# A change to a kernel

A Trainium2 kernel in raw Bass. Each change is traced through the code before it is run; then its result is given, and at the end why.

## The inputs

The reference program's inputs, by name, type and shape:

~~~text
L0_attn_x: float32 [4, 1024, 128]
L0_attn_qkv_w: float32 [384, 128]
L0_attn_qkv_b: float32 [384]
L0_attn_out_w: float32 [128, 128]
L0_attn_out_b: float32 [128]
L0_ffn_ws1: float32 [128, 128]
L0_ffn_bs1: float32 [128]
L0_ffn_ws2: float32 [128, 128]
L0_ffn_bs2: float32 [128]
L0_ffn_We1: float32 [31, 128, 128]
L0_ffn_Be1: float32 [31, 128]
L0_ffn_We2: float32 [31, 128, 128]
L0_ffn_Be2: float32 [31, 128]
L0_ffn_Wr: float32 [128, 31]
L0_ffn_br: float32 [31]
~~~

## The kernel

This version passes the check below. Parts that the changes do not touch are left out, as marked.

~~~python
from contextlib import ExitStack
import concourse.bass as bass
from concourse import mybir
F32 = mybir.dt.float32
BF16 = mybir.dt.bfloat16
I32 = mybir.dt.int32
U32 = mybir.dt.uint32
ALU = mybir.AluOpType
ACT = mybir.ActivationFunctionType
AXX = mybir.AxisListType.X
P = 128
LN_EPS = 1e-5
FEATURE_EPS = 1e-6
DEN_EPS = 1e-6
RSQRT_SEED = 0x5F3759DF
def macaron_kernel(nc, x_in, qkv_w, qkv_b, out_w, out_b, ws1, bs1, ws2, bs2,
                   we1, be1, we2, be2, wr, br, out):
    BATCH, SEQ, D = x_in.shape
    E, _, F = we1.shape
    TOPK = 3
    HEADS, HD = 16, D // 16
    HA = HD + 1
    TILES = BATCH * SEQ // P
    GROUPS = 2
    GT = TILES // GROUPS
    BT = SEQ // P
    QUADS = GT // 4
    PAIRS = GT * P * TOPK
    SLOT_TILES = PAIRS // P - 1 + E
    CH = 3
    CHUNKS = SLOT_TILES // CH
    RING = 4
    RP = 32
    W_COLS = 2 * F + 1
    assert D == P and F == P and SLOT_TILES % CH == 0 and (CHUNKS - 2) % RING == 0
    HEAD_CUTS = [(0, 6), (6, 11), (11, 16)]
    x_tok = x_in.rearrange("b (t p) d -> p (b t) d", p=P)
    out_tok = out.rearrange("b (t p) d -> p (b t) d", p=P)
    def scratch(name):
        rows = [nc.dram_tensor(f"{name}{g}", [SLOT_TILES * P, D], F32, kind="Internal").ap() for g in range(GROUPS)]
        return rows, [r.rearrange("(c u p) d -> p c u d", u=CH, p=P) for r in rows]
    xs_rows, xs_chunks = scratch("xs_rows")
    ys_rows, ys_chunks = scratch("ys_rows")
    with ExitStack() as ctx:
        def sb(name, shape, dt=F32):
            return ctx.enter_context(nc.sbuf_tensor(name, shape, dt))
        def sem(name):
            return ctx.enter_context(nc.semaphore(name))
        bank = [ctx.enter_context(nc.psum_tensor(f"bank{i}", [P, 512], F32)) for i in range(8)]
        experts = sb("experts", [P, E, W_COLS])
        be1_rows = sb("be1_rows", [E, F])
        be2_aug = sb("be2_aug", [P, 4, D])
        wr_sb = sb("wr_sb", [P, E])
        br_all = sb("br_all", [P, E])
        ws1_sb = sb("ws1_sb", [P, F])
        ws2_sb = sb("ws2_sb", [P, D])
        bs1_col = sb("bs1_col", [P, 1])
        attn_wT = sb("attn_wT", [P, 4, D])
        bias_parts = sb("bias_parts", [1, 3, 4 * D], BF16)
        bias3 = sb("bias3", [3, 4 * D], BF16)
        ident = sb("ident", [P, P])
        tri = sb("tri", [P, P])
        before = sb("before", [P, P], BF16)
# ... lines 64 to 68 left out
        xn = sb("xn", [P, TILES, D])
        xnT = sb("xnT", [P, GT * P])
        sharedT = sb("sharedT", [P, GT * P])
        def norm_buffers(name, n):
            return [sb(f"{name}_stats", [P, n, 6])] + [
                sb(f"{name}_{what}", [P, n], I32 if what == "bits" else F32)
                for what in ("mean", "var", "rstd", "a", "b", "bits", "bits_value", "shift")]
# ... lines 76 to 87 left out
        one_hot = sb("one_hot", [P, GT, TOPK, E], BF16)
        hot_slots = sb("hot_slots", [P, GT, TOPK, E])
# ... lines 90 to 92 left out
        gatesT = sb("gatesT", [P, QUADS, P])
# ... lines 94 to 98 left out
        run_base = sb("run_base", [P, E])
        zero_row = sb("zero_row", [P, E])
        slot_of = sb("slot_of", [P, GT, E])
        slot_f = sb("slot_f", [P, GT, TOPK])
        slots = sb("slots", [P, TILES, TOPK], U32)
# ... lines 104 to 109 left out
        bias_row = y_flat[0:1, 4 * D:8 * D]
        bias_part = y_flat[0:1, 8 * D:12 * D]
# ... lines 112 to 122 left out
        kv = w_ring[:].rearrange("p r u w -> p (r u w)")[:, 0:2 * HEADS * HA * HD].rearrange(
            "p (b h e d) -> p b h e d", b=2, e=HA, d=HD)
        weighed = hot_slots[:].rearrange("p t k e -> p (t k e)")[:, 0:HEADS * HA * HD].rearrange(
            "p (h e d) -> p h e d", e=HA, d=HD)
# ... lines 127 to 136 left out
        bias_split = sem("bias_split")
# ... lines 138 to 142 left out
        dve_step = sem("dve_step")
# ... lines 144 to 155 left out
        slots_ready = sem("slots_ready")
        tile_expert_ready = sem("tile_expert_ready")
        expert_row_done = sem("expert_row_done")
        shared_h_done = sem("shared_h_done")
        sharedT_ready = sem("sharedT_ready")
# ... lines 161 to 163 left out
        shared_out_read = sem("shared_out_read")
        router_done = sem("router_done")
        xs_scattered = [sem(f"xs_scattered{g}") for g in range(GROUPS)]
# ... lines 167 to 183 left out
        features_ready = sem("features_ready")
        kv_ready = sem("kv_ready")
        kv_ready_pool = sem("kv_ready_pool")
        sums_done = sem("sums_done")
        sums_read = sem("sums_read")
# ... lines 189 to 191 left out
        q_o_transposed = sem("q_o_transposed")
# ... lines 193 to 199 left out
        N_ROUTER_W = 6 + 8
        N_ATTN_W = 4
        N_EXPERT_W = 3
        def stored_before(c):
            return [(c - r + RING - 1) // RING for r in range(RING)]
        def chunk_steps(eng, q, step):
            first = q * CHUNKS
            for c in range(2):
                step(first + c, 0, c == 0, False)
            loops = (CHUNKS - 2) // RING - 1
            with eng.Fori(0, loops) as i:
                for c in range(RING):
                    step(first + 2 + c, i, False, False)
            for c in range(2 + RING * loops, CHUNKS):
                step(first + c, 0, False, c == CHUNKS - 1)
        def of_chunk(chunks, c, i):
            if isinstance(i, int):
                return chunks[:, c + RING * i, :, :]
            return chunks[:, bass.ds(i * RING + c, 1), :, :].rearrange("p c u d -> p (c u) d")
        def wait_chunks(eng, semaphore, n, i, each=1):
            if isinstance(i, int):
                if n + RING * i > 0:
                    eng.wait_ge(semaphore, each * (n + RING * i))
            else:
                eng.wait_ge(semaphore, i * (RING * each) + each * n)
        DVE_OUTERS = 6
        def outer(eng, n):
            eng.wait_ge(features_ready, n + 1)
            if n >= 2:
                eng.wait_ge(sums_done, n - 1)
            k = qk[:, n % 2, D:2 * D].rearrange("p (h d) -> p h d", h=HEADS)
            eng.tensor_tensor(kv[:, n % 2, :, :, :], k.unsqueeze(2).broadcast_to([P, HEADS, HA, HD]),
                              v_aug[:, n % 2, :, :].unsqueeze(3).broadcast_to([P, HEADS, HA, HD]), ALU.mult
                              ).then_inc(kv_ready if n % GT < DVE_OUTERS else kv_ready_pool, 1)
        def wait_outer(eng, n):
            g, t = n // GT, n % GT
            if t < DVE_OUTERS:
                eng.wait_ge(kv_ready, g * DVE_OUTERS + t + 1)
            else:
                eng.wait_ge(kv_ready_pool, g * (GT - DVE_OUTERS) + t - DVE_OUTERS + 1)
        block = ctx.enter_context(nc.Block())
        @block.sync
        def _(sp):
            def load(dst, src, done):
                sp.dma_start(dst, src).then_inc(done, 16)
            def zero_slots(g):
                sp.dma_start(xs_rows[g].rearrange("(t p) d -> p t d", p=P),
                             zeros.unsqueeze(1).broadcast_to([P, SLOT_TILES, D])).then_inc(slots_zeroed[g], 16)
            load(x[:, 0:GT, :], x_tok[:, 0:GT, :], x_loaded[0])
            load(wr_sb[:], wr, router_w_loaded)
# ... lines 250 to 266 left out
            zero_slots(1)
            sp.wait_ge(bias_split, 1)
            load(bias3[:], bias_parts[:], bias_loaded)
            def load_slots(q):
                g = q % GROUPS
                sp.wait_ge(xs_scattered[g], 16 * GT * TOPK * (q // GROUPS + 1))
                def load_chunk(C, i):
                    wait_chunks(sp, xs_transposed, C - RING + 1, i)
                    sp.dma_start(xs_in[:, C % RING, :, :], of_chunk(xs_chunks[g], C - q * CHUNKS, i)
                                 ).then_inc(xs_loaded[C % RING], 16)
                def step(C, i, head, tail):
                    if head:
                        load_chunk(C, i)
                        load_chunk(C + 1, i)
                    if C + 2 < (q + 1) * CHUNKS:
                        load_chunk(C + 2, i)
# ... lines 283 to 290 left out
        def _(pool):
            pool.memset(be2_aug[:], 0.0).then_inc(zeros_made, 1)
            pool.memset(zeros, 0.0).then_inc(zeros_made, 1)
            made = [0]
            def link(ins):
                made[0] += 1
                ins.then_inc(pool_step, 1)
                pool.wait_ge(pool_step, made[0])
            pool.memset(ident[:], 0.0)
            pool.memset(tri[:], 1.0)
# ... lines 301 to 314 left out
            link(pool.affine_select(out=head_mask[:], in_=head_mask[:], compare_op=ALU.is_ge, fill=0.0, base=0,
                                    pattern=[[-HD, HEADS], [0, HA]], channel_multiplier=1))
            pool.affine_select(out=head_mask[:], in_=head_mask[:], compare_op=ALU.is_ge, fill=0.0, base=HD - 1,
                               pattern=[[HD, HEADS], [0, HA]], channel_multiplier=-1).then_inc(consts_made, 1)
            def scatter(q):
                g = q % GROUPS
                pool.wait_ge(slots_zeroed[g], 16)
                pool.wait_ge(slots_ready, q + 1)
                for t in range(g * GT, (g + 1) * GT):
                    for k in range(TOPK):
                        pool.indirect_dma_start(xs_rows[g], bass.IndirectOffsetOnAxis(slots[:, t, k:k + 1], 0),
                                                xn[:, t, :], None).then_inc(xs_scattered[g], 16)
            def gather(q):
                g = q % GROUPS
                for r, n in enumerate(stored_before((q + 1) * CHUNKS)):
                    pool.wait_ge(ys_stored[r], 16 * n)
                for j in range(QUADS):
                    n = q * QUADS + j
                    if n >= 2:
                        pool.wait_ge(y_gathered[n % 2], 16 * 4 * TOPK * (n // 2))
                    for t in range(g * GT + 4 * j, g * GT + 4 * j + 4):
                        for k in range(TOPK):
                            pool.indirect_dma_start(y_tok[:, t, k, :], None, ys_rows[g],
                                                    bass.IndirectOffsetOnAxis(slots[:, t, k:k + 1], 0)
                                                    ).then_inc(y_gathered[n % 2], 16)
# ... lines 340 to 350 left out
        def _(act):
            def copy(dst, src):
                return act.activation(dst, src, ACT.Copy)
            act.wait_ge(w_transposed, 1)
            copy(attn_wT[:], bank[2][:].rearrange("p (c d) -> p c d", c=4)).then_inc(consts_made, 1)
            def route(q):
                g = q % GROUPS
                act.wait_ge(group_norm_ready, q + 1)
                if q >= GROUPS:
                    act.wait_ge(xs_scattered[g], 16 * GT * TOPK * (q // GROUPS))
                for j in range(1, QUADS, 2):
                    for t in range(4 * j, 4 * j + 4):
                        ins = act.activation(xn[:, g * GT + t, :], x[:, g * GT + t, :], ACT.Identity,
                                             bias=group_norm[8][:, t:t + 1], scale=group_norm[3][:, t:t + 1])
                    ins.then_inc(xn_ready_act, 1)
                for j in range(QUADS):
                    act.wait_ge(xn_transposed, q * QUADS + j + 1)
                    copy(xnT[:, 512 * j:512 * j + 512], bank[j % 2][:]).then_inc(xnT_ready, 1)
                act.wait_ge(exp_asked, q + 1)
                act.activation(probs[:, :, 0:E], logits[:, :, 0:E], ACT.Exp).then_inc(exp_done, 1)
                for j in range(QUADS):
                    act.wait_ge(shared_h_done, q * QUADS + j + 1)
                    act.activation(sharedT[:, 512 * j:512 * j + 512], bank[2 + j % 2][:], ACT.Gelu,
                                   bias=bs1_col[:]).then_inc(sharedT_ready, 1)
                act.wait_ge(gates_transposed, q + 1)
                copy(gatesT[:].rearrange("p j t -> p (j t)"), bank[0][:]).then_inc(gatesT_ready, 1)
            def run_experts(q):
                g = q % GROUPS
                def store(C, i):
                    wait_chunks(act, ys_ready, C + 1, i)
                    act.dma_start(of_chunk(ys_chunks[g], C - q * CHUNKS, i), ys_out[:, C % RING, :, :]
                                  ).then_inc(ys_stored[C % RING], 16)
                def results(C, i):
                    wait_chunks(act, y_done, C + 1, i)
                    if C >= RING:
                        act.wait_ge(ys_stored[C % RING], 16 * (C // RING) + (i * 16 if not isinstance(i, int) else 0))
                    elif not isinstance(i, int):
                        act.wait_ge(ys_stored[C % RING], i * 16)
                    copy(ys_out[:, C % RING, :, :].rearrange("p u d -> p (u d)"),
                                    bank[4 + C % 2][:, 0:CH * P]).then_inc(ys_ready, 1)
                def step(C, i, head, tail):
                    wait_chunks(act, h_done, C + 1, i)
                    wait_chunks(act, y_done, C - 1, i)
                    for u in range(CH):
                        ins = act.activation(hT[:, C % 2, u * P:(u + 1) * P], bank[2 + C % 2][:, u * P:(u + 1) * P],
                                             ACT.Gelu, bias=w_ring[:, C % RING, u, 2 * F:2 * F + 1])
                    ins.then_inc(hT_ready, 1)
                    if not head:
                        results(C - 1, i)
                    if C - q * CHUNKS >= 2:
                        store(C - 2, i)
                    if tail:
                        store(C - 1, i)
                        results(C, i)
                        store(C, i)
                chunk_steps(act, q, step)
            def attend(g):
                first = g * GT
                def normed(j):
                    n = g * QUADS + j
                    act.wait_ge(norm_ready, n + 1)
                    if n >= 1:
                        act.wait_ge(xa_transposed, n)
                    for i in range(4):
                        ins = act.activation(xa[:, i, :], x[:, first + 4 * j + i, :], ACT.Identity,
                                             bias=shift4[:, i:i + 1], scale=rstd4[:, i:i + 1])
                    ins.then_inc(xa_ready, 1)
                def turned(j):
                    n = g * QUADS + j
                    act.wait_ge(xa_transposed, n + 1)
                    copy(xaT[:, n % 2, :], bank[0][:]).then_inc(xaT_ready, 1)
                def features(t):
                    n = first + t
                    act.wait_ge(qkv_done, n + 1)
                    if n >= 2:
                        act.wait_ge(sums_read, n - 1)
                        act.wait_ge(state_done, n - 1)
                    act.activation(qk_relu[:], bank[1][:, 0:2 * D], ACT.Relu).then_inc(relu_done, 1)
                    copy(v_aug[:, n % 2, :, 0:HD],
                         bank[1][:, 2 * D:3 * D].rearrange("p (h e) -> p h e", h=HEADS))
                    act.wait_ge(relu_done, n + 1)
                    act.activation(qk[:, n % 2, :], qk_relu[:], ACT.Copy, bias=FEATURE_EPS
                                   ).then_inc(features_ready, 1)
                def transposed(t):
                    n = g * (GT + 1) + t
                    act.wait_ge(q_o_transposed, n + 1)
                    lo, hi = (0, 1) if t == 0 else (1, 2) if t == GT else (0, 2)
                    copy(q_oT[:, lo:hi, :], bank[7][:, lo * P:hi * P].rearrange("p (c t) -> p c t", t=P)
                         ).then_inc(q_oT_ready, 1)
                def attended(t):
                    act.wait_ge(projected, first + t + 1)
                    copy(x[:, first + t, :], bank[7][:, 2 * P:3 * P]).then_inc(x_attended, 1)
# ... lines 443 to 468 left out
        def _(pe):
# ... lines 470 to 476 left out
            def route(q):
                g = q % GROUPS
                for j in range(QUADS):
                    pe.wait_ge(xn_ready_act if j % 2 else xn_ready, q * QUADS // 2 + j // 2 + 1)
                    if q * QUADS + j >= 2:
                        pe.wait_ge(xnT_ready, q * QUADS + j - 1)
                    for i in range(4):
                        ins = pe.transpose(bank[j % 2][:, i * P:(i + 1) * P], xn[:, g * GT + 4 * j + i, :], ident[:])
                    ins.then_inc(xn_transposed, 1)
                for t in range(GT):
                    if t % 4 == 0:
                        pe.wait_ge(xnT_ready, q * QUADS + t // 4 + 1)
                    ins = pe.matmul(bank[6][:, t * RP:t * RP + E], xnT[:, t * P:(t + 1) * P], wr_sb[:],
                                    start=True, stop=True)
                ins.then_inc(logits_done, 1)
                if q == 0:
                    pe.wait_ge(consts_made, 3)
                for j in range(QUADS):
                    if q * QUADS + j >= 2:
                        pe.wait_ge(sharedT_ready, q * QUADS + j - 1)
                    pe.matmul(bank[2 + j % 2][:], ws1_sb[:], xnT[:, 512 * j:512 * j + 512],
                              start=True, stop=True).then_inc(shared_h_done, 1)
                pe.wait_ge(chosen_ready, q + 1)
                for t in range(GT):
                    ins = pe.matmul(bank[6][:, 0:E], ones[:], chosen[:, t, :], start=t == 0, stop=t == GT - 1)
                ins.then_inc(counts_done, 1)
                pe.matmul(bank[7][:, 0:GT * E], before[:], chosen[:].rearrange("p t e -> p (t e)"),
                          start=True, stop=False, skip_group_check=True)
                for s in range(1, GT):
                    ins = pe.matmul(bank[7][:, s * E:GT * E], ones[:], chosen[:, 0:GT - s, :].rearrange("p t e -> p (t e)"),
                              start=False, stop=s == GT - 1, skip_group_check=True)
                ins.then_inc(ranks_done, 1)
                pe.wait_ge(gates_ready, q + 1)
                for j in range(QUADS):
                    ins = pe.transpose(bank[0][:, j * P:(j + 1) * P],
                                       gates[:, 4 * j:4 * j + 4, :].rearrange("p t e -> p (t e)"), ident[:])
                ins.then_inc(gates_transposed, 1)
                pe.wait_ge(tile_expert_ready, q + 1)
                pe.matmul(bank[6][0:1, P:2 * P], tile_expert[:], ident[:], start=True, stop=True
                          ).then_inc(expert_row_done, 1)
                pe.wait_ge(gatesT_ready, q + 1)
                for j in range(QUADS):
                    pe.wait_ge(sharedT_ready, q * QUADS + j + 1)
                    if q * QUADS + j >= 2:
                        pe.wait_ge(shared_out_read, q * QUADS + j - 1)
                    for i in range(4):
                        o = bank[4 + j % 2][:, i * P:(i + 1) * P]
                        t = 4 * j + i
                        pe.matmul(o, sharedT[:, t * P:(t + 1) * P], ws2_sb[:], start=True, stop=False)
                        ins = pe.matmul(o, gatesT[:, j, :], be2_aug[:, i, :],
                                        start=False, stop=True)
                    ins.then_inc(shared_out_done, 1)
            def run_experts(q):
                pe.wait_ge(router_done, 2 * (q // 2 + 1))
                def transposes(C, i):
                    r = C % RING
                    pe.wait_ge(xs_loaded[r], 16 * (C // RING + 1) + (i * 16 if not isinstance(i, int) else 0))
                    wait_chunks(pe, xsT_ready, C - 1, i)
                    for u in range(CH):
                        ins = pe.transpose(bank[C % 2][:, u * P:(u + 1) * P], xs_in[:, r, u, :], ident[:])
                    ins.then_inc(xs_transposed, 1)
                def down(C, i):
                    wait_chunks(pe, hT_ready, C + 1, i)
                    wait_chunks(pe, ys_ready, C - 1, i)
                    for u in range(CH):
                        ins = pe.matmul(bank[4 + C % 2][:, u * P:(u + 1) * P], hT[:, C % 2, u * P:(u + 1) * P],
                                        w_ring[:, C % RING, u, F:2 * F], start=True, stop=True)
                    ins.then_inc(y_done, 1)
                def step(C, i, head, tail):
                    if head:
                        transposes(C, i)
                    if not tail:
                        transposes(C + 1, i)
                    wait_chunks(pe, xsT_ready, C + 1, i)
                    wait_chunks(pe, weights_copied, C + 1, i)
                    wait_chunks(pe, hT_ready, C - 1, i)
                    for u in range(CH):
                        ins = pe.matmul(bank[2 + C % 2][:, u * P:(u + 1) * P], w_ring[:, C % RING, u, 0:F],
                                        xsT[:, C % 2, u * P:(u + 1) * P], start=True, stop=True)
                    ins.then_inc(h_done, 1)
                    if not head:
                        down(C - 1, i)
                    if tail:
                        down(C, i)
                chunk_steps(pe, q, step)
            def attend(g):
                first = g * GT
                burst0 = g * (GT + 1)
                def quad(j):
                    n = g * QUADS + j
                    pe.wait_ge(xa_ready, n + 1)
                    if n >= 1:
                        pe.wait_ge(xaT_ready, n)
                    for i in range(4):
                        ins = pe.transpose(bank[0][:, i * P:(i + 1) * P], xa[:, i, :], ident[:])
                    ins.then_inc(xa_transposed, 1)
                def project(t):
                    n = first + t
                    if t % 4 == 0:
                        pe.wait_ge(xaT_ready, n // 4 + 1)
                    if n >= 1:
                        pe.wait_ge(features_ready, n)
                    o = bank[1][:, 0:3 * D]
                    pe.matmul(o, xaT[:, (n // 4) % 2, (t % 4) * P:(t % 4 + 1) * P],
                              attn_wT[:, 0:3, :].rearrange("p c d -> p (c d)"), start=True, stop=False)
                    pe.matmul(o, ones[0:3, :], bias3[:, 0:3 * D], start=False, stop=True).then_inc(qkv_done, 1)
                def running_sums(t):
                    n = first + t
                    wait_outer(pe, n)
                    if n >= 1:
                        pe.wait_ge(sums_read, n)
                    for c, (a, b) in enumerate(HEAD_CUTS):
                        ins = pe.matmul(bank[2 + c][:, 0:(b - a) * HA * HD], tri[:],
                                        kv[:, n % 2, a:b, :, :].rearrange("p h e d -> p (h e d)"),
                                        start=True, stop=True)
                    ins.then_inc(sums_done, 1)
                    if n >= 1:
                        pe.wait_ge(state_ready, n - n // BT)
                    pe.matmul(bank[5][:, 0:HEADS * HA], qk[:, n % 2, D:2 * D],
                              v_aug[:, n % 2, :, :].rearrange("p h e -> p (h e)"), start=t % BT == 0,
                              stop=True, skip_group_check=True).then_inc(state_done, 1)
                def burst(t):
                    n = burst0 + t
                    if t > 0:
                        pe.wait_ge(attn_o_ready, first + t)
                    if n >= 1:
                        pe.wait_ge(x_attended, first + max(t - 1, 0))
                        pe.wait_ge(q_oT_ready, n)
                    if t < GT:
                        pe.wait_ge(features_ready, first + t + 1)
                        ins = pe.transpose(bank[7][:, 0:P], qk[:, (first + t) % 2, 0:D], ident[:])
                    if t > 0:
                        ins = pe.transpose(bank[7][:, P:2 * P], attn_o[:], ident[:])
                    ins.then_inc(q_o_transposed, 1)
                    pe.wait_ge(q_oT_ready, n + 1)
                    if t % BT and t < GT:
                        done = (first + t) - (first + t) // BT
                        pe.wait_ge(state_ready, done)
                        if done > 1:
                            pe.wait_ge(carried_read, done - 1)
                        pe.matmul(bank[6][:, 0:HEADS * HA], q_oT[:, 0, :], state[:], start=True, stop=True
                                  ).then_inc(carried_done, 1)
                    if t > 0:
                        o = bank[7][:, 2 * P:3 * P]
                        pe.matmul(o, q_oT[:, 1, :], attn_wT[:, 3, :], start=True, stop=False)
                        pe.matmul(o, ones[0:3, :], bias3[:, 3 * D:4 * D], start=False, stop=False)
                        pe.matmul(o, ident[:], x[:, first + t - 1, :], start=False, stop=True).then_inc(projected, 1)
                pe.wait_ge(bias_loaded, 16)
                quad(0)
                project(0)
                burst(0)
                project(1)
                running_sums(0)
                project(2)
                for t in range(GT):
                    if t % 4 == 1 and t + 3 < GT:
                        quad(t // 4 + 1)
                    if t + 1 < GT:
                        running_sums(t + 1)
                    burst(t + 1)
                    if t + 3 < GT:
                        project(t + 3)
            for layer in range(2):
                if layer == 0:
                    route(0)
                    route(1)
                run_experts(2 * layer)
                run_experts(2 * layer + 1)
# ... lines 645 to 649 left out
        def _(dve):
            steps = [0]
            def link(ins):
                steps[0] += 1
                ins.then_inc(dve_step, 1)
                dve.wait_ge(dve_step, steps[0])
            NORM_STAGES = 17
# ... lines 657 to 691 left out
            def norm_stats(q):
                for k in range(NORM_STAGES):
                    ins = norm_stage(k, (q % GROUPS) * GT, GT, group_norm)
                    if k == NORM_STAGES - 1:
                        ins.then_inc(group_norm_ready, 1)
                        dve.wait_ge(group_norm_ready, q + 1)
                    else:
                        link(ins)
            def over_tiles(a):
                return a.unsqueeze(1).broadcast_to([P, GT, E])
            def group_stats(q):
                g = q % GROUPS
                if q < GROUPS:
                    dve.wait_ge(x_loaded[g], 16)
                else:
                    dve.wait_ge(x_attended, (g + 1) * GT)
                if q > 0:
                    dve.wait_ge(xn_ready_act, QUADS // 2 * q)
                norm_stats(q)
            def route(q):
# ... lines 712 to 715 left out
                if q >= GROUPS:
                    dve.wait_ge(xs_scattered[g], 16 * GT * TOPK * (q // GROUPS))
                for j in range(0, QUADS, 2):
                    for t in range(4 * j, 4 * j + 4):
# ... lines 720 to 730 left out
                    for k in range(QUAD_STAGES):
                        quad_stage(1, 0, k)
                if q == 0:
                    dve.wait_ge(w_transposed, 1)
                    dve.wait_ge(attn_w_loaded, 16 * N_ATTN_W)
                    dve.tensor_copy(experts[:, :, 2 * F], bank[3][:, 0:E]).then_inc(consts_made, 1)
                    for k in range(3):
                        ins = dve.tensor_copy(bias_parts[:, k, :], bias_row[:])
                        if k == 2:
                            break
                        link(ins)
                        link(dve.tensor_copy(bias_part[:], bias_parts[:, k, :]))
                        link(dve.tensor_tensor(bias_row[:], bias_row[:], bias_part[:], ALU.subtract))
                    ins.then_inc(bias_split, 1)
                    dve.wait_ge(router_w_loaded, 16 * N_ROUTER_W)
                lg, pr = logits[:, :, 0:E], probs[:, :, 0:E]
                dve.wait_ge(logits_done, q + 1)
                link(dve.tensor_tensor(lg, bank[6][:].rearrange("p (t e) -> p t e", e=RP)[:, :, 0:E],
                                       over_tiles(br_all[:]), ALU.add))
                link(dve.tensor_reduce(row_max[:], lg, AXX, ALU.max))
                dve.tensor_tensor(lg, lg, row_max[:].unsqueeze(2).broadcast_to([P, GT, E]), ALU.subtract
# ... lines 752 to 766 left out
                link(dve.tensor_tensor(chosen_a[:], one_hot[:, :, 0, :], one_hot[:, :, 1, :], ALU.add))
                dve.tensor_tensor(chosen[:], chosen_a[:], one_hot[:, :, 2, :], ALU.add).then_inc(chosen_ready, 1)
                dve.wait_ge(chosen_ready, q + 1)
                dve.tensor_tensor(gates[:, :, 0:E], pr, chosen[:], ALU.mult).then_inc(gates_ready, 1)
                dve.wait_ge(counts_done, q + 1)
                link(dve.tensor_scalar(count_i[:], bank[6][:, 0:E], float(P - 1), None, ALU.add))
# ... lines 773 to 776 left out
                link(dve.tensor_tensor(run_base[:], run_end[:], run_tiles[:], ALU.subtract))
                link(dve.tensor_reduce(tile_expert[:], ended[:], AXX, ALU.add))
                dve.tensor_scalar(tile_expert[:], tile_expert[:], float(E - 1), None, ALU.min
                                  ).then_inc(tile_expert_ready, 1)
                link(dve.tensor_scalar(run_base[:], run_base[:], float(P), None, ALU.mult))
                dve.wait_ge(ranks_done, q + 1)
                link(dve.tensor_tensor(slot_of[:], bank[7][:, 0:GT * E].rearrange("p (t e) -> p t e", e=E),
                                       over_tiles(run_base[:]), ALU.add))
                link(dve.tensor_tensor(hot_slots[:], one_hot[:],
                                       slot_of[:].unsqueeze(2).broadcast_to([P, GT, TOPK, E]), ALU.mult))
                link(dve.tensor_reduce(slot_f[:], hot_slots[:], AXX, ALU.add))
                dve.tensor_copy(slots[:, first:first + GT, :], slot_f[:]).then_inc(slots_ready, 1)
                dve.wait_ge(expert_row_done, q + 1)
                link(dve.tensor_copy(expert_tab[0:1, g * P:g * P + P], bank[6][0:1, P:2 * P]))
                for j in range(QUADS):
                    dve.wait_ge(shared_out_done, q * QUADS + j + 1)
                    xq = x[:, first + 4 * j:first + 4 * j + 4, :].rearrange("p t d -> p (t d)")
                    dve.scalar_tensor_tensor(out=xq, in0=bank[4 + j % 2][:], scalar=0.5, in1=xq,
                                             op0=ALU.mult, op1=ALU.add).then_inc(shared_out_read, 1)
                dve.wait_ge(shared_out_read, QUADS * (q + 1))
                dve.tensor_copy(scratch_col[:], row_max[:, 0:1]).then_inc(router_done, 1)
                dve.wait_ge(router_done, q + 1)
            def run_experts(q):
                g = q % GROUPS
                def expert_ids_of(c, n, i):
                    at = g * P + c * CH
                    at = slice(at, at + n * CH) if isinstance(i, int) else bass.ds(i * (RING * CH) + at, n * CH)
                    _, ids = nc.values_load_multi_w_load_instructions(
                        expert_tab[0:1, at], engines=(mybir.EngineType.DVE,), min_val=0, max_val=E - 1,
                        skip_runtime_bounds_check_because="the table's values are capped at E - 1")
                    return {c + k: ids[k * CH:(k + 1) * CH] for k in range(n)}
                def weights(C, i):
                    wait_chunks(dve, y_done, C - RING + 1, i)
                    for u, e in enumerate(ids[C - q * CHUNKS]):
                        ins = dve.tensor_copy(w_ring[:, C % RING, u:u + 1, :], experts[:, bass.ds(e, 1), :])
                    ins.then_inc(weights_copied, 1)
                def turned(C, i):
                    wait_chunks(dve, xs_transposed, C + 1, i)
                    wait_chunks(dve, h_done, C - 1, i)
                    dve.tensor_copy(xsT[:, C % 2, :], bank[C % 2][:, 0:CH * P]).then_inc(xsT_ready, 1)
                ids = {}
                def step(C, i, head, tail):
                    c = C - q * CHUNKS
                    if c < 2 or (c - 2) % RING == 0:
                        a, b = (0, 2) if c == 0 else (2, 3) if c == 1 else (c + 1, min(c + 1 + RING, CHUNKS))
                        ids.update(expert_ids_of(a, b - a, i))
                    if head:
                        weights(C, i)
                        turned(C, i)
                    if not tail:
                        weights(C + 1, i)
                        turned(C + 1, i)
                    if q == 1 and c >= CHUNKS - RING:
                        for k in range((c - CHUNKS + RING) * 5, (c - CHUNKS + RING) * 5 + 5):
                            quad_stage(0, 0, k)
                if q == 0:
                    dve.wait_ge(experts_loaded, 32)
                chunk_steps(dve, q, step)
            def add_choice(q, j, k):
                n = q * QUADS + j
                if k == 0:
                    dve.wait_ge(y_gathered[n % 2], 16 * 4 * TOPK * (n // 2 + 1))
                first = (q % GROUPS) * GT + 4 * j
                for t in range(first, first + 4):
                    ins = dve.scalar_tensor_tensor(out=x[:, t, :], in0=y_tok[:, t, k, :],
                                                   scalar=half_gate[:, t, k:k + 1], in1=x[:, t, :],
                                                   op0=ALU.mult, op1=ALU.add)
                return ins
            QUAD_STAGES = TOPK + NORM_STAGES
            quad_step = [0]
            def mark(ins):
                steps[0] += 1
                ins.then_inc(dve_step, 1)
                return steps[0]
            def quad_stage(g, j, k):
                n = g * QUADS + j
                if k > 0:
                    dve.wait_ge(dve_step, quad_step[0])
                if k < TOPK:
                    ins = add_choice(g, j, k)
                else:
                    ins = norm_stage(k - TOPK, g * GT + 4 * j, 4, quad_norm)
                quad_step[0] = mark(ins)
                if k == QUAD_STAGES - 1:
                    dve.wait_ge(dve_step, quad_step[0])
                    if n >= 1:
                        dve.wait_ge(xa_ready, n)
                    dve.tensor_copy(rstd4[:], quad_norm[3][:])
                    dve.tensor_copy(shift4[:], quad_norm[8][:]).then_inc(norm_ready, 1)
            def attend(g):
                first = g * GT
                def gap(t, k):
                    if t == 0:
                        for i in range(4 * k, 4 * k + 4):
                            quad_stage(g, 1, i)
                    elif t <= GT - 8 + 4:
                        j = (t + 3) // 4 + 1
                        if j < QUADS:
                            quad_stage(g, j, 5 * ((t + 3) % 4) + k)
                def apply(t):
                    n = first + t
                    dve.wait_ge(sums_done, n + 1)
                    qh = qk[:, n % 2, 0:D].rearrange("p (h d) -> p h d", h=HEADS)
                    for c, (a, b) in enumerate(HEAD_CUTS):
                        s = bank[2 + c][:, 0:(b - a) * HA * HD].rearrange("p (h e d) -> p h e d", e=HA, d=HD)
                        ins = dve.tensor_tensor(weighed[:, a:b, :, :], s,
                                                qh[:, a:b, :].unsqueeze(2).broadcast_to([P, b - a, HA, HD]), ALU.mult)
                    ins.then_inc(sums_read, 1)
                    gap(t, 1)
                    dve.wait_ge(sums_read, n + 1)
                    summed = mark(dve.tensor_reduce(num_den[:], weighed[:], AXX, ALU.add))
                    gap(t, 2)
                    dve.wait_ge(dve_step, summed)
                    if t % BT:
                        dve.wait_ge(carried_done, n - n // BT)
                        nd = num_den[:].rearrange("p h e -> p (h e)")
                        ins = dve.tensor_tensor(nd, nd, bank[6][:, 0:HEADS * HA], ALU.add)
                        ins.then_inc(carried_read, 1)
                        gap(t, 3)
                        dve.wait_ge(carried_read, n - n // BT)
                    else:
                        gap(t, 3)
                    guarded = mark(dve.tensor_scalar(den[:], num_den[:, :, HD], DEN_EPS, None, ALU.max))
                    gap(t, 4)
                    dve.wait_ge(dve_step, guarded)
                    inverted = mark(dve.reciprocal(den_inv[:], den[:]))
                    if t % BT != BT - 1:
                        dve.wait_ge(state_done, n + 1)
                        dve.tensor_tensor(state[:], bank[5][:, 0:HEADS * HA],
                                          head_mask[:].rearrange("p h e -> p (h e)"), ALU.mult
                                          ).then_inc(state_ready, 1)
                    dve.wait_ge(dve_step, inverted)
                    if n >= 1:
                        dve.wait_ge(q_o_transposed, g * (GT + 1) + t + min(t, 1))
                    dve.tensor_tensor(attn_o[:].rearrange("p (h e) -> p h e", h=HEADS), num_den[:, :, 0:HD],
                                      den_inv[:].unsqueeze(2).broadcast_to([P, HEADS, HD]), ALU.mult
                                      ).then_inc(attn_o_ready, 1)
# ... lines 914 to 917 left out
                    gap(t, 0)
                    apply(t)
            for layer in range(2):
                if layer == 0:
                    route(0)
                    route(1)
                run_experts(2 * layer)
                run_experts(2 * layer + 1)
                for g in range(GROUPS):
                    if layer == 0:
                        attend(g)
                        route(GROUPS + g)
                    else:
                        for j in range(QUADS):
                            for k in range(TOPK - 1):
                                link(add_choice(GROUPS + g, j, k))
                            add_choice(GROUPS + g, j, TOPK - 1).then_inc(x_final, 1)
_INS = ['L0_attn_x', 'L0_attn_qkv_w', 'L0_attn_qkv_b', 'L0_attn_out_w', 'L0_attn_out_b',
        'L0_ffn_ws1', 'L0_ffn_bs1', 'L0_ffn_ws2', 'L0_ffn_bs2', 'L0_ffn_We1', 'L0_ffn_Be1',
        'L0_ffn_We2', 'L0_ffn_Be2', 'L0_ffn_Wr', 'L0_ffn_br']
def kernel(**inputs):
# ... lines 939 to 944 left out
    for name in _INS:
        a = _np.ascontiguousarray(inputs[name])
        arrays[f"in_{name}_dram"] = a
        args.append(nc.dram_tensor(f"in_{name}_dram", a.shape, _mybir.dt.from_np(a.dtype), kind="ExternalInput").ap())
    shape = inputs['L0_attn_x'].shape
    args.append(nc.dram_tensor("out_0_dram", shape, _mybir.dt.float32, kind="ExternalOutput").ap())
# ... lines 951 to 954 left out
~~~

## The check

Each version is built for the chip and then run in the instruction-level simulator with its race detector on. The run must end, and the outputs must be finite and agree with the reference within bounds. A version can fail by a data race, a semaphore race, a deadlock, NaN or inf, wrong values, a read of memory that it has not written, or a refusal by the build. The simulator fills memory that was never written with NaN and refuses most reads of bytes that still belong to an earlier tile. The race detector takes semaphore waits and drains, with what follows from them, as order. Queue order serves between TensorE's matmuls and transposes, except in the row-tile case below; on another engine it does not order a compute instruction's write after an earlier compute instruction's read, whatever the distance. It also counts as data races, when nothing orders them, two engines on one PSUM bank and 32-partition quadrant, reads included; two matmuls from different row tiles of one tiling mode into one bank and quadrant; and two Pool instructions in which different Q7 cores both read or both write the same 16 partitions, the cores being counted from each operand's start partition. A wait on an engine's compute instruction covers its earlier compute instructions. Most reads of SBUF or PSUM bytes last written under another tensor's name are refused, padding included.

## Change 1, to the kernel above

~~~diff
--- before.py
+++ after.py
@@ -25,6 +25,7 @@
     GT = TILES // GROUPS
     BT = SEQ // P
     QUADS = GT // 4
+    SLOT_PARTS = [(0, 4), (4, GT)]
     PAIRS = GT * P * TOPK
     SLOT_TILES = PAIRS // P - 1 + E
     CH = 3
@@ -34,6 +35,7 @@
     W_COLS = 2 * F + 1
     assert D == P and F == P and SLOT_TILES % CH == 0 and (CHUNKS - 2) % RING == 0
     HEAD_CUTS = [(0, 6), (6, 11), (11, 16)]
+    CUTS = len(HEAD_CUTS)
     x_tok = x_in.rearrange("b (t p) d -> p (b t) d", p=P)
     out_tok = out.rearrange("b (t p) d -> p (b t) d", p=P)
     def scratch(name):
@@ -226,7 +228,7 @@
         def outer(eng, n):
             eng.wait_ge(features_ready, n + 1)
             if n >= 2:
-                eng.wait_ge(sums_done, n - 1)
+                eng.wait_ge(sums_done, CUTS * (n - 1))
             k = qk[:, n % 2, D:2 * D].rearrange("p (h d) -> p h d", h=HEADS)
             eng.tensor_tensor(kv[:, n % 2, :, :, :], k.unsqueeze(2).broadcast_to([P, HEADS, HA, HD]),
                               v_aug[:, n % 2, :, :].unsqueeze(3).broadcast_to([P, HEADS, HA, HD]), ALU.mult
@@ -319,11 +321,12 @@
             def scatter(q):
                 g = q % GROUPS
                 pool.wait_ge(slots_zeroed[g], 16)
-                pool.wait_ge(slots_ready, q + 1)
-                for t in range(g * GT, (g + 1) * GT):
-                    for k in range(TOPK):
-                        pool.indirect_dma_start(xs_rows[g], bass.IndirectOffsetOnAxis(slots[:, t, k:k + 1], 0),
-                                                xn[:, t, :], None).then_inc(xs_scattered[g], 16)
+                for i, (a, b) in enumerate(SLOT_PARTS):
+                    pool.wait_ge(slots_ready, len(SLOT_PARTS) * q + i + 1)
+                    for t in range(g * GT + a, g * GT + b):
+                        for k in range(TOPK):
+                            pool.indirect_dma_start(xs_rows[g], bass.IndirectOffsetOnAxis(slots[:, t, k:k + 1], 0),
+                                                    xn[:, t, :], None).then_inc(xs_scattered[g], 16)
             def gather(q):
                 g = q % GROUPS
                 for r, n in enumerate(stored_before((q + 1) * CHUNKS)):
@@ -370,7 +373,7 @@
                 act.activation(probs[:, :, 0:E], logits[:, :, 0:E], ACT.Exp).then_inc(exp_done, 1)
                 for j in range(QUADS):
                     act.wait_ge(shared_h_done, q * QUADS + j + 1)
-                    act.activation(sharedT[:, 512 * j:512 * j + 512], bank[2 + j % 2][:], ACT.Gelu,
+                    act.activation(sharedT[:, 512 * j:512 * j + 512], bank[j % 2][:], ACT.Gelu,
                                    bias=bs1_col[:]).then_inc(sharedT_ready, 1)
                 act.wait_ge(gates_transposed, q + 1)
                 copy(gatesT[:].rearrange("p j t -> p (j t)"), bank[0][:]).then_inc(gatesT_ready, 1)
@@ -423,7 +426,7 @@
                     n = first + t
                     act.wait_ge(qkv_done, n + 1)
                     if n >= 2:
-                        act.wait_ge(sums_read, n - 1)
+                        act.wait_ge(sums_read, CUTS * (n - 1))
                         act.wait_ge(state_done, n - 1)
                     act.activation(qk_relu[:], bank[1][:, 0:2 * D], ACT.Relu).then_inc(relu_done, 1)
                     copy(v_aug[:, n % 2, :, 0:HD],
@@ -491,11 +494,25 @@
                 ins.then_inc(logits_done, 1)
                 if q == 0:
                     pe.wait_ge(consts_made, 3)
+                def shared_h(j):
+                    if j >= 2:
+                        pe.wait_ge(sharedT_ready, q * QUADS + j - 1)
+                    pe.matmul(bank[j % 2][:], ws1_sb[:], xnT[:, 512 * j:512 * j + 512],
+                              start=True, stop=True).then_inc(shared_h_done, 1)
+                def shared_out(j):
+                    pe.wait_ge(sharedT_ready, q * QUADS + j + 1)
+                    for i in range(4):
+                        t = 4 * j + i
+                        pe.matmul(bank[2 + j][:, i * P:(i + 1) * P], sharedT[:, t * P:(t + 1) * P], ws2_sb[:],
+                                  start=i == 0, stop=False, skip_group_check=True)
+                shared_h(0)
+                shared_h(1)
+                if q > 0:
+                    pe.wait_ge(shared_out_read, q * QUADS)
                 for j in range(QUADS):
-                    if q * QUADS + j >= 2:
-                        pe.wait_ge(sharedT_ready, q * QUADS + j - 1)
-                    pe.matmul(bank[2 + j % 2][:], ws1_sb[:], xnT[:, 512 * j:512 * j + 512],
-                              start=True, stop=True).then_inc(shared_h_done, 1)
+                    if j + 2 < QUADS:
+                        shared_h(j + 2)
+                    shared_out(j)
                 pe.wait_ge(chosen_ready, q + 1)
                 for t in range(GT):
                     ins = pe.matmul(bank[6][:, 0:E], ones[:], chosen[:, t, :], start=t == 0, stop=t == GT - 1)
@@ -516,15 +533,9 @@
                           ).then_inc(expert_row_done, 1)
                 pe.wait_ge(gatesT_ready, q + 1)
                 for j in range(QUADS):
-                    pe.wait_ge(sharedT_ready, q * QUADS + j + 1)
-                    if q * QUADS + j >= 2:
-                        pe.wait_ge(shared_out_read, q * QUADS + j - 1)
                     for i in range(4):
-                        o = bank[4 + j % 2][:, i * P:(i + 1) * P]
-                        t = 4 * j + i
-                        pe.matmul(o, sharedT[:, t * P:(t + 1) * P], ws2_sb[:], start=True, stop=False)
-                        ins = pe.matmul(o, gatesT[:, j, :], be2_aug[:, i, :],
-                                        start=False, stop=True)
+                        ins = pe.matmul(bank[2 + j][:, i * P:(i + 1) * P], gatesT[:, j, :], be2_aug[:, i, :],
+                                        start=False, stop=True, skip_group_check=True)
                     ins.then_inc(shared_out_done, 1)
             def run_experts(q):
                 pe.wait_ge(router_done, 2 * (q // 2 + 1))
@@ -583,13 +594,12 @@
                 def running_sums(t):
                     n = first + t
                     wait_outer(pe, n)
-                    if n >= 1:
-                        pe.wait_ge(sums_read, n)
                     for c, (a, b) in enumerate(HEAD_CUTS):
-                        ins = pe.matmul(bank[2 + c][:, 0:(b - a) * HA * HD], tri[:],
-                                        kv[:, n % 2, a:b, :, :].rearrange("p h e d -> p (h e d)"),
-                                        start=True, stop=True)
-                    ins.then_inc(sums_done, 1)
+                        if n >= 1:
+                            pe.wait_ge(sums_read, CUTS * (n - 1) + c + 1)
+                        pe.matmul(bank[2 + c][:, 0:(b - a) * HA * HD], tri[:],
+                                  kv[:, n % 2, a:b, :, :].rearrange("p h e d -> p (h e d)"),
+                                  start=True, stop=True).then_inc(sums_done, 1)
                     if n >= 1:
                         pe.wait_ge(state_ready, n - n // BT)
                     pe.matmul(bank[5][:, 0:HEADS * HA], qk[:, n % 2, D:2 * D],
@@ -608,6 +618,8 @@
                     if t > 0:
                         ins = pe.transpose(bank[7][:, P:2 * P], attn_o[:], ident[:])
                     ins.then_inc(q_o_transposed, 1)
+                    if 1 <= t < GT - 2:
+                        project(t + 2)
                     pe.wait_ge(q_oT_ready, n + 1)
                     if t % BT and t < GT:
                         done = (first + t) - (first + t) // BT
@@ -622,6 +634,7 @@
                         pe.matmul(o, ones[0:3, :], bias3[:, 3 * D:4 * D], start=False, stop=False)
                         pe.matmul(o, ident[:], x[:, first + t - 1, :], start=False, stop=True).then_inc(projected, 1)
                 pe.wait_ge(bias_loaded, 16)
+                pe.wait_ge(slots_ready, len(SLOT_PARTS) * (GROUPS + g))
                 quad(0)
                 project(0)
                 burst(0)
@@ -634,8 +647,6 @@
                     if t + 1 < GT:
                         running_sums(t + 1)
                     burst(t + 1)
-                    if t + 3 < GT:
-                        project(t + 3)
             for layer in range(2):
                 if layer == 0:
                     route(0)
@@ -734,14 +745,6 @@
                     dve.wait_ge(w_transposed, 1)
                     dve.wait_ge(attn_w_loaded, 16 * N_ATTN_W)
                     dve.tensor_copy(experts[:, :, 2 * F], bank[3][:, 0:E]).then_inc(consts_made, 1)
-                    for k in range(3):
-                        ins = dve.tensor_copy(bias_parts[:, k, :], bias_row[:])
-                        if k == 2:
-                            break
-                        link(ins)
-                        link(dve.tensor_copy(bias_part[:], bias_parts[:, k, :]))
-                        link(dve.tensor_tensor(bias_row[:], bias_row[:], bias_part[:], ALU.subtract))
-                    ins.then_inc(bias_split, 1)
                     dve.wait_ge(router_w_loaded, 16 * N_ROUTER_W)
                 lg, pr = logits[:, :, 0:E], probs[:, :, 0:E]
                 dve.wait_ge(logits_done, q + 1)
@@ -780,22 +783,33 @@
                                   ).then_inc(tile_expert_ready, 1)
                 link(dve.tensor_scalar(run_base[:], run_base[:], float(P), None, ALU.mult))
                 dve.wait_ge(ranks_done, q + 1)
-                link(dve.tensor_tensor(slot_of[:], bank[7][:, 0:GT * E].rearrange("p (t e) -> p t e", e=E),
-                                       over_tiles(run_base[:]), ALU.add))
-                link(dve.tensor_tensor(hot_slots[:], one_hot[:],
-                                       slot_of[:].unsqueeze(2).broadcast_to([P, GT, TOPK, E]), ALU.mult))
-                link(dve.tensor_reduce(slot_f[:], hot_slots[:], AXX, ALU.add))
-                dve.tensor_copy(slots[:, first:first + GT, :], slot_f[:]).then_inc(slots_ready, 1)
+                for a, b in SLOT_PARTS:
+                    link(dve.tensor_tensor(slot_of[:, a:b, :],
+                                           bank[7][:, a * E:b * E].rearrange("p (t e) -> p t e", e=E),
+                                           run_base[:].unsqueeze(1).broadcast_to([P, b - a, E]), ALU.add))
+                    link(dve.tensor_tensor(hot_slots[:, a:b, :, :], one_hot[:, a:b, :, :],
+                                           slot_of[:, a:b, :].unsqueeze(2).broadcast_to([P, b - a, TOPK, E]),
+                                           ALU.mult))
+                    link(dve.tensor_reduce(slot_f[:, a:b, :], hot_slots[:, a:b, :, :], AXX, ALU.add))
+                    dve.tensor_copy(slots[:, first + a:first + b, :], slot_f[:, a:b, :]).then_inc(slots_ready, 1)
                 dve.wait_ge(expert_row_done, q + 1)
                 link(dve.tensor_copy(expert_tab[0:1, g * P:g * P + P], bank[6][0:1, P:2 * P]))
                 for j in range(QUADS):
                     dve.wait_ge(shared_out_done, q * QUADS + j + 1)
                     xq = x[:, first + 4 * j:first + 4 * j + 4, :].rearrange("p t d -> p (t d)")
-                    dve.scalar_tensor_tensor(out=xq, in0=bank[4 + j % 2][:], scalar=0.5, in1=xq,
+                    dve.scalar_tensor_tensor(out=xq, in0=bank[2 + j][:], scalar=0.5, in1=xq,
                                              op0=ALU.mult, op1=ALU.add).then_inc(shared_out_read, 1)
                 dve.wait_ge(shared_out_read, QUADS * (q + 1))
                 dve.tensor_copy(scratch_col[:], row_max[:, 0:1]).then_inc(router_done, 1)
                 dve.wait_ge(router_done, q + 1)
+            def split_biases():
+                for k in range(3):
+                    ins = dve.tensor_copy(bias_parts[:, k, :], bias_row[:])
+                    if k < 2:
+                        link(ins)
+                        link(dve.tensor_copy(bias_part[:], bias_parts[:, k, :]))
+                        link(dve.tensor_tensor(bias_row[:], bias_row[:], bias_part[:], ALU.subtract))
+                ins.then_inc(bias_split, 1)
             def run_experts(q):
                 g = q % GROUPS
                 def expert_ids_of(c, n, i):
@@ -875,15 +889,15 @@
                             quad_stage(g, j, 5 * ((t + 3) % 4) + k)
                 def apply(t):
                     n = first + t
-                    dve.wait_ge(sums_done, n + 1)
                     qh = qk[:, n % 2, 0:D].rearrange("p (h d) -> p h d", h=HEADS)
                     for c, (a, b) in enumerate(HEAD_CUTS):
                         s = bank[2 + c][:, 0:(b - a) * HA * HD].rearrange("p (h e d) -> p h e d", e=HA, d=HD)
-                        ins = dve.tensor_tensor(weighed[:, a:b, :, :], s,
-                                                qh[:, a:b, :].unsqueeze(2).broadcast_to([P, b - a, HA, HD]), ALU.mult)
-                    ins.then_inc(sums_read, 1)
+                        dve.wait_ge(sums_done, CUTS * n + c + 1)
+                        dve.tensor_tensor(weighed[:, a:b, :, :], s,
+                                          qh[:, a:b, :].unsqueeze(2).broadcast_to([P, b - a, HA, HD]), ALU.mult
+                                          ).then_inc(sums_read, 1)
                     gap(t, 1)
-                    dve.wait_ge(sums_read, n + 1)
+                    dve.wait_ge(sums_read, CUTS * (n + 1))
                     summed = mark(dve.tensor_reduce(num_den[:], weighed[:], AXX, ALU.add))
                     gap(t, 2)
                     dve.wait_ge(dve_step, summed)
@@ -921,6 +935,7 @@
                 if layer == 0:
                     route(0)
                     route(1)
+                    split_biases()
                 run_experts(2 * layer)
                 run_experts(2 * layer + 1)
                 for g in range(GROUPS):
~~~

### Trace

1. Hunks in order.
- `SLOT_PARTS` and `CUTS` = 3 are added.
- `outer` scales its `sums_done` wait.
- `scatter` waits `slots_ready` per part.
- ACT Gelu reads `bank[j % 2]`, and `features` scales `sums_read`.
- PE route: `shared_h` goes to banks 0/1. `shared_out` goes to banks 2..5 with one start per bank, moved before `chosen_ready`. The bias matmuls accumulate later.
- `running_sums` waits and increments per cut.
- `project(t + 2)` moves into `burst(t)`; `attend` gains a `slots_ready` wait.
- DVE: the bias split moves after `route(1)`, slots are computed in two parts, `xq` reads `bank[2 + j]`, and `apply` waits and increments per cut.

2. Sizes. `bank[6]` viewed with e=32 gives GT = 16, so QUADS = 4. `weighed` needs 16·9·8 = 1152 elements of 16·3·E, so E ≥ 24. With the divisibility assert this gives E = 31, 78 slot tiles, CHUNKS = 26. Cuts are at most 6·72 = 432 columns, and `GT * E` = 496 fits `bank[7]`. `bank[2 + j]` for j = 3 is bank 5, which exists.

3. Accumulation in banks 2..5. Does one start per bank suffice? The i=0 matmul has `start=True` and writes all 128 partitions, so it clears the written bits of the whole 2 KiB bank in all four quadrants, as the Trainium skill's page on PSUM states. Columns 128..511 then have clear bits, so i=1..3 overwrite and set them. The later `gatesT` matmuls, `start=False`, add. Between the halves PE touches only banks 0, 6, 7 and other members of 2..5. Each j has its own bank, so no start clears a neighbour.

4. Banks 0/1 for `shared_h`. Their last readers are the `xnT` copies. The logits loop at t=12 waits `xnT_ready` ≥ 4q+4, which is all four. `shared_h(2)` waits `sharedT_ready` ≥ 4q+1, `shared_h(3)` waits 4q+2: the Gelu of the same bank. The gates transposes into bank 0 come after `shared_out(3)` waited 4q+4. The next route's bank 0 write follows PE's own `gatesT_ready` wait. Order holds throughout.

5. Banks 2..5, first use. Bank 2 is read by the ACT copy of `attn_wT`, bank 3 by the DVE copy into `experts`. Both increment `consts_made`, and PE waits 3 before any of it. For q=1, `shared_out_read` ≥ 4 covers DVE's reads. For q=2, banks 2..5 were last read by DVE in attend(0). The `xn_ready` threshold q·2+1 = 5 is reached only by DVE's later route(2) writes, which cover them (the increment line itself is left out).

6. Early read of `ws2_sb`. Who says it is loaded? `shared_out(0)` waits `sharedT_ready`. ACT gives that after `exp_asked`, which follows `logits_done` in DVE's code, after DVE's `router_w_loaded` wait on all 14 loads. The load list is partly left out, but the six plus eight likely include the router and shared weights.

7. Can PE stall there? It needs Gelu, which needs `exp_asked`, which needs `logits_done`, already incremented. DVE does not need `counts_done` until `chosen` is out. No cycle.

8. Removed `shared_out_read` waits at the end of route: what did they cover? DVE reads of bank 7 (`slot_of`) and bank 6 (`expert_tab`).
- Route(0) to route(1): PE waits `xn_ready` 3, given in DVE's route(1).
- run_experts: `router_done` 2, then 4, covers them.
- Route(2) to attend(1): bank 7 is written by `burst(0)`. The new wait is `slots_ready` ≥ 2·3 = 6, the last copy of route(2). For attend(0) it is 4, already reached.
- Bank 6 in attend(1): t=1 waits `state_ready` ≥ 17−2 = 15. Attend(0) gave 16−2 = 14, so a new increment is needed, later than `expert_tab`.
- Banks 2..4 in attend(1): `wait_outer(16)` needs `kv_ready` 7, DVE's first outer after route(2), past all `xq` reads. Bank 5 comes after that on PE.

9. Per-cut counters. Tile 0: `sums_done` 1,2,3, DVE waits 1,2,3 and gives `sums_read` 1,2,3. Tile 1 cut c waits `sums_read` c+1, the read of the same bank. Tile 31 cut 2 waits 93 = 3·31 reads. `outer(n)` needs 3(n−1): all sums of tile n−2, which used the same `kv` half. `features(n)` needs 3(n−1) reads, likewise. The reduce waits 3(n+1). DVE's read of `qk` is ordered through `kv_ready` or `kv_ready_pool`, both behind `features_ready`. One engine increments each semaphore.

10. `project` inside `burst`. Bursts 1..13 give projects 3..15, with 0, 1, 2 ahead: each exactly once. Project(4) falls in `burst(2)`, loop t=1, after `quad(1)` was issued; project(8) in loop t=5, after `quad(2)`. `features(t+2)` overwrites the `qk` half that `burst(t)` transposes; the transpose precedes the project on PE, and matmuls complete in program order as the Trainium skill's page on TensorE says. Bank 1 is protected by `features_ready` ≥ n.

11. Does the move cause a deadlock? Project(t+2) now waits for `features(t+1)`, and at t+2 = 4, 8, 12 for `turned`, before `burst(t)` gives `projected`. If ACT placed `attended(t-1)` ahead of `features(t+1)`, there would be a cycle. ACT's calling order is in left-out lines. Dependencies permit the safe order: `features(t+1)` needs project(t+1)'s `qkv_done`, tile t−1's sums reads and `state_done` t, all issued before `burst(t)`. Nothing printed shows the bad order; this remains a risk.

12. Bias split. `bias_row` was waited for through `attn_w_loaded` in route(0), and each step is linked. SP waits `bias_split` before `load_slots(0)`, and DVE reaches the split without needing slots loaded. The bytes lie in `y_flat`, whose visible later writer would be the gathers; they wait `ys_stored`, behind `xs_loaded`, behind SP's `bias_split` wait. PE waits `bias_loaded` before use.

13. Slot parts. `scatter(q)` waits 2q+1 for tiles 0..3 and 2q+2 for 4..15; DVE writes the second part in disjoint bytes. Each copy follows a linked reduce. DMA count stays 48 per group, so the `xs_scattered` thresholds hold. `xn` tiles are finished before `slots_ready`, through the transposes and `ranks_done`. Shapes [P, 4 or 12, 3, 31] agree, and each DVE instruction has one PSUM operand.

14. Weighing. No printed line gives a fault. The riskiest new access is `burst(0)` of attend(1) into bank 7, closed by `pe.wait_ge(slots_ready, len(SLOT_PARTS) * (GROUPS + g))`. The residual risk is a hang from ACT's unseen order around `project(t + 2)`. The forecast is a pass.

Verdict before the run: it passes the check (chance of passing: 82 in 100).

### Result

The version passed the check.

## Why change 1 passed

A near version failed with a data race:

~~~text
PsumBankConflict: PSUM bank conflict (core 0): PE WRITE(bank7) and the earlier DVE READ(bank7) both use PSUM bank 7, partitions 0-31, and nothing orders them: the earlier instruction is DVE instruction #879 and engine PE is only synchronized with DVE instructions through #873.
Prior Instruction I-6675 : DVE TensorTensor out=[dt.float32@slot_of_set+124:[[496, 128], [1, 372]]] in=[dt.float32@bank7_set+124:[[512, 128], [1, 372]], dt.float32@run_base_set:[[31, 128], [0, 12], [1, 31]]] op=AluOpType.add  update:S[dve_step]++1
[cut]
~~~

From that version to this one:

~~~diff
--- before.py
+++ after.py
@@ -505,5 +505,5 @@
                         t = 4 * j + i
                         pe.matmul(bank[2 + j][:, i * P:(i + 1) * P], sharedT[:, t * P:(t + 1) * P], ws2_sb[:],
-                                  start=True, stop=False, skip_group_check=True)
+                                  start=i == 0, stop=False, skip_group_check=True)
                 shared_h(0)
                 shared_h(1)
@@ -635,4 +635,5 @@
                         pe.matmul(o, ident[:], x[:, first + t - 1, :], start=False, stop=True).then_inc(projected, 1)
                 pe.wait_ge(bias_loaded, 16)
+                pe.wait_ge(slots_ready, len(SLOT_PARTS) * (GROUPS + g))
                 quad(0)
                 project(0)
~~~

The easiest place to break is PE's return to bank 7 after route(2). The change removes the end-of-route waits on `shared_out_read`. In the passing kernel the j = 2 wait asked for 2·4 + 2 − 1 = 9, the first `xq` read of route(2), which DVE issues after its `slot_of` read of `bank[7]`.

In the changed version PE's last printed wait on DVE in route is `tile_expert_ready`. The next one that orders bank 7 is `pe.wait_ge(slots_ready, len(SLOT_PARTS) * (GROUPS + g))`, with value 2·3 = 6 for g = 1, the last copy of route(2).

The near version lacks that wait. Its message names DVE #879, reading `bank7_set+124` over 372 elements: 4·31 and 12·31, the second slot part. PE was synchronized only through #873. Counting back over the first part's copy, reduce, multiply and add, and the `run_base` scaling, #873 is the `tile_expert` write. The PE instruction is not named; it is likely the transpose of `burst(0)` in attend(1). The other line that differs, `start=i == 0`, orders nothing between engines and has no part in this race. By the code it mends a second fault, which the message does not report: with `start=True` for every i, the last start clears the bits of the first three outputs, and the later bias matmuls would overwrite them instead of adding.

The rule comes from the check and the message: two engines on one PSUM bank and quadrant need an order. The Trainium skill's page on PSUM says that such an overlap is a hardware error on the chip with damaged data. How the timing would fall on a chip is not run.

The trace in hindsight. The forecast was right. Step 8 decided it: it listed the removed waits, reached bank 7 in attend(1) and closed it with the wait for 6.

Step 3 is false in "PE touches only banks 0, 6, 7": `shared_h(3)` also writes bank 1. Step 13 is false in "each DVE instruction has one PSUM operand": of the four per part, only the `slot_of` add reads PSUM.

Step 8's "17−2 = 15" takes BT = 8, which follows from the printed shapes (1024 // 128); the threshold would still exceed attend(0)'s count by one for BT = 8, 16 or 32. Its `kv_ready` closure, step 5's `xn_ready`, step 6's load list, step 11's ACT order and step 12's `bias_row` loading rest on left-out lines. The pass settles step 11's doubt of a hang, in the simulator.

To carry over. When a change removes waits at the end of one phase, list each PSUM bank the other engine still reads there, and find for each the wait that stands before the next phase's first write to that bank.
